# Expert block loads on the sync queue take their row offsets from an SBUF table through registers

A Trainium2 kernel in raw Bass, reviewed for correctness before it was run.

## The reference

~~~python
import numpy as np
import jax
import jax.numpy as jnp
def _softmax(x, axis=-1):
    return jax.nn.softmax(x, axis=axis)
def _gelu(x):
    return jax.nn.gelu(x, approximate=True)
def _silu(x):
    return jax.nn.silu(x)
def _sigmoid(x):
    return jax.nn.sigmoid(x)
def _layernorm(x, axis=-1, eps=1e-05):
    m = jnp.mean(x, axis=axis, keepdims=True)
    v = jnp.var(x, axis=axis, keepdims=True)
    return (x - m) / jnp.sqrt(v + eps)
def _scatter_add(tgt, idx, src, axis=0):
    return tgt.at[idx].add(src)
def _segment_sum(src, seg, n):
    return jax.ops.segment_sum(src, seg, n)
kernel_name = 'mk_vit_tower_d1_tok_img1024_r4_26cbeb'
def setup_inputs(seed: int=0):
    np.random.seed(seed)
    _w = jnp.asarray
    def _rec_inputs():
        import jax
        import jax.numpy as jnp
        _rk = jax.random.key(seed)
        x = -0.00016672 + 0.999947 * jax.random.normal(jax.random.fold_in(_rk, 1), (32, 3, 112, 112), jnp.float32)
        return x
    x = _rec_inputs()
    def _L0_tok_setup():
        import jax, jax.numpy as jnp
        import numpy as np
        IMG = 96
        P = 16
        C = 3
        D = 256
        B = 64
        key = jax.random.key(seed)
        kx, kw, kb = jax.random.split(key, 3)
        fan_in = C * P * P
        bound = 1.0 / np.sqrt(fan_in)
        x = jax.random.normal(kx, (B, C, IMG, IMG), dtype=jnp.float32)
        W = jax.random.uniform(kw, (D, fan_in), dtype=jnp.float32, minval=-bound, maxval=bound)
        b = jax.random.uniform(kb, (D,), dtype=jnp.float32, minval=-bound, maxval=bound)
        return {'x': x, 'W': W, 'b': b}
    _L0_tok_all = _L0_tok_setup()
    _L0_tok_in = {k: v for k, v in _L0_tok_all.items() if k in ('W', 'b')}
    del _L0_tok_all
    def _L0_attn_setup():
        import jax, jax.numpy as jnp
        import numpy as np
        import math
        N_EMBD = 256
        N_HEAD = 16
        HEAD_DIM = N_EMBD // N_HEAD // 2
        DEPTH = 1
        LAMBDA_INIT = 0.8 - 0.6 * math.exp(-0.3 * (DEPTH - 1))
        EPS = 1e-05
        key = jax.random.key(seed)
        ks = jax.random.split(key, 8)
        B, T, C = (4, 256, N_EMBD)
        x = jax.random.normal(ks[0], (B, T, C), dtype=jnp.float32)
        w_attn = jax.random.normal(ks[1], (C, 3 * C), dtype=jnp.float32) * (1.0 / math.sqrt(C))
        w_proj = jax.random.normal(ks[2], (C, C), dtype=jnp.float32) * (1.0 / math.sqrt(C))
        lambda_q1 = jax.random.normal(ks[3], (HEAD_DIM,), dtype=jnp.float32) * 0.1
        lambda_q2 = jax.random.normal(ks[4], (HEAD_DIM,), dtype=jnp.float32) * 0.1
        lambda_k1 = jax.random.normal(ks[5], (HEAD_DIM,), dtype=jnp.float32) * 0.1
        lambda_k2 = jax.random.normal(ks[6], (HEAD_DIM,), dtype=jnp.float32) * 0.1
        gamma = jnp.ones((2 * HEAD_DIM,), dtype=jnp.float32)
        return {'x': x, 'w_attn': w_attn, 'w_proj': w_proj, 'lambda_q1': lambda_q1, 'lambda_q2': lambda_q2, 'lambda_k1': lambda_k1, 'lambda_k2': lambda_k2, 'gamma': gamma}
    _L0_attn_all = _L0_attn_setup()
    _L0_attn_in = {k: v for k, v in _L0_attn_all.items() if k in ('w_attn', 'w_proj', 'lambda_q1', 'lambda_q2', 'lambda_k1', 'lambda_k2', 'gamma')}
    del _L0_attn_all
    def _L0_ffn_setup():
        import jax, jax.numpy as jnp
        import numpy as np
        DIM = 256
        MOE_HID = 128
        SHARED_HID = 512
        N_EXPERTS = 16
        TOP_K = 2
        NORM_TOPK_PROB = True
        key = jax.random.key(seed)
        ks = jax.random.split(key, 9)
        s = 0.02
        x = jax.random.normal(ks[0], (2, 256, DIM), dtype=jnp.float32)
        Wg = jax.random.normal(ks[1], (N_EXPERTS, DIM), dtype=jnp.float32) * s
        We_gate = jax.random.normal(ks[2], (N_EXPERTS, MOE_HID, DIM), dtype=jnp.float32) * s
        We_up = jax.random.normal(ks[3], (N_EXPERTS, MOE_HID, DIM), dtype=jnp.float32) * s
        We_down = jax.random.normal(ks[4], (N_EXPERTS, DIM, MOE_HID), dtype=jnp.float32) * s
        Ws_gate = jax.random.normal(ks[5], (SHARED_HID, DIM), dtype=jnp.float32) * s
        Ws_up = jax.random.normal(ks[6], (SHARED_HID, DIM), dtype=jnp.float32) * s
        Ws_down = jax.random.normal(ks[7], (DIM, SHARED_HID), dtype=jnp.float32) * s
        Wsg = jax.random.normal(ks[8], (1, DIM), dtype=jnp.float32) * s
        return {'x': x, 'Wg': Wg, 'We_gate': We_gate, 'We_up': We_up, 'We_down': We_down, 'Ws_gate': Ws_gate, 'Ws_up': Ws_up, 'Ws_down': Ws_down, 'Wsg': Wsg}
    _L0_ffn_all = _L0_ffn_setup()
    _L0_ffn_in = {k: v for k, v in _L0_ffn_all.items() if k in ('Wg', 'We_gate', 'We_up', 'We_down', 'Ws_gate', 'Ws_up', 'Ws_down', 'Wsg')}
    del _L0_ffn_all
    return {'x': x, 'L0_tok_W': _L0_tok_in['W'], 'L0_tok_b': _L0_tok_in['b'], 'L0_attn_w_attn': _L0_attn_in['w_attn'], 'L0_attn_w_proj': _L0_attn_in['w_proj'], 'L0_attn_lambda_q1': _L0_attn_in['lambda_q1'], 'L0_attn_lambda_q2': _L0_attn_in['lambda_q2'], 'L0_attn_lambda_k1': _L0_attn_in['lambda_k1'], 'L0_attn_lambda_k2': _L0_attn_in['lambda_k2'], 'L0_attn_gamma': _L0_attn_in['gamma'], 'L0_ffn_Wg': _L0_ffn_in['Wg'], 'L0_ffn_We_gate': _L0_ffn_in['We_gate'], 'L0_ffn_We_up': _L0_ffn_in['We_up'], 'L0_ffn_We_down': _L0_ffn_in['We_down'], 'L0_ffn_Ws_gate': _L0_ffn_in['Ws_gate'], 'L0_ffn_Ws_up': _L0_ffn_in['Ws_up'], 'L0_ffn_Ws_down': _L0_ffn_in['Ws_down'], 'L0_ffn_Wsg': _L0_ffn_in['Wsg']}
def reference(x, L0_tok_W, L0_tok_b, L0_attn_w_attn, L0_attn_w_proj, L0_attn_lambda_q1, L0_attn_lambda_q2, L0_attn_lambda_k1, L0_attn_lambda_k2, L0_attn_gamma, L0_ffn_Wg, L0_ffn_We_gate, L0_ffn_We_up, L0_ffn_We_down, L0_ffn_Ws_gate, L0_ffn_Ws_up, L0_ffn_Ws_down, L0_ffn_Wsg):
    import jax
    import jax.numpy as jnp
    def _L0_tok_ref(x, W, b):
        import jax, jax.numpy as jnp
        import numpy as np
        IMG = 96
        P = 16
        C = 3
        D = 256
        B = 64
        Bsz, Cc, H, Wd = x.shape
        gh, gw = (H // P, Wd // P)
        patches = x.reshape(Bsz, Cc, gh, P, gw, P).transpose(0, 2, 4, 1, 3, 5)
        patches = patches.reshape(Bsz, gh * gw, Cc * P * P)
        return jnp.einsum('bnf,df->bnd', patches, W) + b
    def _L0_attn_ref(x, w_attn, w_proj, lambda_q1, lambda_q2, lambda_k1, lambda_k2, gamma):
        import jax, jax.numpy as jnp
        import numpy as np
        import math
        N_EMBD = 256
        N_HEAD = 16
        HEAD_DIM = N_EMBD // N_HEAD // 2
        DEPTH = 1
        LAMBDA_INIT = 0.8 - 0.6 * math.exp(-0.3 * (DEPTH - 1))
        EPS = 1e-05
        B, T, C = x.shape
        H, hd = (N_HEAD, HEAD_DIM)
        qkv = x @ w_attn
        q, k, v = jnp.split(qkv, 3, axis=-1)
        q = q.reshape(B, T, 2 * H, hd).transpose(0, 2, 1, 3)
        k = k.reshape(B, T, 2 * H, hd).transpose(0, 2, 1, 3)
        v = v.reshape(B, T, H, 2 * hd).transpose(0, 2, 1, 3)
        q = q * hd ** (-0.5)
        att = jnp.einsum('bhtd,bhsd->bhts', q, k) * (1.0 / math.sqrt(hd))
        causal = jnp.tril(jnp.ones((T, T), dtype=bool))
        att = jnp.where(causal, att, -jnp.inf)
        att = jax.nn.softmax(att, axis=-1)
        lam1 = jnp.exp(jnp.sum(lambda_q1 * lambda_k1))
        lam2 = jnp.exp(jnp.sum(lambda_q2 * lambda_k2))
        lambda_full = lam1 - lam2 + LAMBDA_INIT
        att = att.reshape(B, H, 2, T, T)
        att = att[:, :, 0] - lambda_full * att[:, :, 1]
        out = jnp.einsum('bhts,bhsd->bhtd', att, v)
        rms = jax.lax.rsqrt(jnp.mean(out * out, axis=-1, keepdims=True) + EPS)
        out = out * rms * gamma
        out = (1.0 - LAMBDA_INIT) * out
        out = out.transpose(0, 2, 1, 3).reshape(B, T, C)
        return out @ w_proj
    def _L0_ffn_ref(x, Wg, We_gate, We_up, We_down, Ws_gate, Ws_up, Ws_down, Wsg):
        import jax, jax.numpy as jnp
        import numpy as np
        DIM = 256
        MOE_HID = 128
        SHARED_HID = 512
        N_EXPERTS = 16
        TOP_K = 2
        NORM_TOPK_PROB = True
        B, S, D = x.shape
        xt = x.reshape(-1, D)
        gates = jax.nn.softmax(xt @ Wg.T, axis=-1)
        scores, inds = jax.lax.top_k(gates, TOP_K)
        if NORM_TOPK_PROB:
            scores = scores / jnp.sum(scores, axis=-1, keepdims=True)
        g = jnp.einsum('td,ehd->teh', xt, We_gate)
        u = jnp.einsum('td,ehd->teh', xt, We_up)
        h = jax.nn.silu(g) * u
        y_all = jnp.einsum('teh,edh->ted', h, We_down)
        y_sel = jnp.take_along_axis(y_all, inds[:, :, None], axis=1)
        y = jnp.sum(y_sel * scores[:, :, None], axis=1)
        shared = jax.nn.silu(xt @ Ws_gate.T) * (xt @ Ws_up.T) @ Ws_down.T
        y = y + jax.nn.sigmoid(xt @ Wsg.T) * shared
        return y.reshape(B, S, D)
    h = _L0_tok_ref(x, L0_tok_W, L0_tok_b)
    h = h + _L0_attn_ref(_layernorm(h, axis=-1), L0_attn_w_attn, L0_attn_w_proj, L0_attn_lambda_q1, L0_attn_lambda_q2, L0_attn_lambda_k1, L0_attn_lambda_k2, L0_attn_gamma)
    h = h + _L0_ffn_ref(_layernorm(h, axis=-1), L0_ffn_Wg, L0_ffn_We_gate, L0_ffn_We_up, L0_ffn_We_down, L0_ffn_Ws_gate, L0_ffn_Ws_up, L0_ffn_Ws_down, L0_ffn_Wsg)
    return h
_drawn_inputs = setup_inputs
def setup_inputs(seed=0):
    import zlib
    import numpy as np
    out = dict(_drawn_inputs(seed))
    spreads = {'L0_attn_gamma': (1.0, 0.2)}
    factors = {'L0_attn_lambda_q1': 3.704,
     'L0_attn_lambda_q2': 6.018,
     'L0_attn_lambda_k1': 7.092,
     'L0_ffn_Wg': 6.968,
     'L0_ffn_We_gate': 6.686,
     'L0_ffn_We_up': 6.469,
     'L0_ffn_We_down': 6.463,
     'L0_ffn_Ws_gate': 4.851,
     'L0_ffn_Ws_up': 4.825,
     'L0_ffn_Ws_down': 4.817,
     'L0_ffn_Wsg': 8.0}
    for name, (base, spread) in spreads.items():
        noise = np.random.default_rng([zlib.crc32(name.encode()), seed]).standard_normal(out[name].shape)
        drawn = base * np.exp(spread * noise) if base else spread * noise
        out[name] = jnp.asarray(drawn.astype(out[name].dtype))
    for name, factor in factors.items():
        out[name] = (out[name] * factor).astype(out[name].dtype)
    return out
~~~

## The kernel before

This version passed the check below.

Parts that the change does not touch are left out, as marked.

~~~python
import math
from contextlib import ExitStack
import concourse.bass as bass
from concourse import mybir
F32 = mybir.dt.float32
F32R = mybir.dt.float32r
BF16 = mybir.dt.bfloat16
I32 = mybir.dt.int32
U32 = mybir.dt.uint32
ALU = mybir.AluOpType
ACT = mybir.ActivationFunctionType
AX = mybir.AxisListType
IMAGES, S, D, PIX = 32, 49, 256, 768
TOK = IMAGES * S
TT = 2 * S
NT = TOK // TT
WTP = 3
KP = PIX // 128
KD = D // 128
HP = 8
VW = 34
VN = 64
SLOT = 64
JT = SLOT + S
IC = JT + 1
NVX = 3
PARTS = 6
QPART = (0, 0, 1, 1, 0, 2)
KPART = (0, 1, 0, 1, 2, 0)
GI = 8
GRP = GI * S
NGRP = TOK // GRP
HALVES = 2 * IMAGES
NQK = 4 * NGRP
FIRST_QK = 6
E, TOPK, HID, SH_HID = 16, 2, 128, 512
BLK = 128
BX = 8
NBLK = (TOK * TOPK + E * (BLK - 1)) // BLK
ROW = D + 1
PADROW = 1 << 20
SH = 8 * S
NSH = TOK // SH
SB = SH_HID // 128
EGU = E * KD * 2 * HID
WE = EGU + E * D
SGU = SB * KD * 2 * HID
WSH = SGU + SB * D
STG = 1024
WSTG = 512
YG = 2
EPS = 1e-5
LAMBDA_INIT = 0.8 - 0.6
BIG = -1e30
C_ID = 0
C_UP = C_ID + 128
C_ONE = C_UP + 128
C_SEL = C_ONE + 128
C_MASK = C_SEL + 128
C_RESET = C_MASK + S
C_IOTA = C_RESET + E * NT
C_BLK = C_IOTA + E
C_TOK = C_BLK + NBLK
C_END = C_TOK + TOPK * NT
def constants():
# ... lines 66 to 74 left out
    c[:, C_IOTA:C_IOTA + E] = np.arange(E)
    c[:, C_BLK:C_BLK + NBLK] = np.arange(NBLK)
    k, i = np.divmod(np.arange(TOPK * NT), NT)
    c[:, C_TOK:C_TOK + TOPK * NT] = k * TOK + i * TT + p[:, None]
    return c
def build(nc, xt, wt, tb, wa, wp, gam, lam, wg, we, wsh, cst, out):
    ctx = ExitStack()
    with ctx:
        V, A, T, G, SP = nc.vector, nc.scalar, nc.tensor, nc.gpsimd, nc.sync
        def sem(name):
            return ctx.enter_context(nc.semaphore(name))
        def bc(ap, shape):
            return ap.broadcast_to(shape)
        slots_x = nc.dram_tensor("slots_x", (NBLK * BLK, ROW), F32, kind="Internal").ap()
        picked = nc.dram_tensor("picked", (TOPK * TOK, D), F32, kind="Internal").ap()
        floor = (nc.sbuf_base + 31) // 32 * 32
        ceiling = nc.sbuf_usable_end // 32 * 32
        class Zone:
            def __init__(self, start, end):
                self.at, self.end = start, end
            def take(self, name, shape, dt=F32):
                size = 2 if dt == BF16 else 4
                for n in shape[1:]:
                    size *= n
                t = nc.alloc_sbuf_tensor_at(name, shape, dt, offset=self.at)
                self.at += (size + 31) // 32 * 32
                assert self.at <= self.end, (name, self.at - self.end)
                return t
        kept = Zone(floor, ceiling)
        keep = kept.take
        cs = keep("cs", [128, C_END])
        ident = cs[:, C_ID:C_ID + 128]
        h = keep("h", [TT, NT, D])
        fc = Zone(kept.at, ceiling)
        xr = [fc.take(f"xr{n}", [128, KP, TT]) for n in range(3)]
        x_h = [fc.take(f"x_h{n}", [128, KP, TT], F32R) for n in range(3)]
        hn2x = keep("hn2x", [TT, NT, ROW])
        assert fc.at <= kept.at
        ids = keep("ids", [TT, TOPK, NT], U32)
        logits = keep("logits", [TT, NT, E + 1])
        mx8 = keep("mx8", [TT, NT, 8])
        ix8 = keep("ix8", [TT, NT, 8], U32)
        slot_u = keep("slot_u", [TT, TOPK, NT], U32)
        w1 = keep("w1", [TT, NT])
        w2 = keep("w2", [TT, NT])
        sig = keep("sig", [TT, NT])
        woff = keep("woff", [1, NBLK // BX + 1, 2 * BX], I32)
        one_bf = keep("one_bf", [128, 128], BF16)
        up_bf = keep("up_bf", [128, 128], BF16)
        euler = keep("euler", [TT, NT])
        inverse_euler = keep("inverse_euler", [TT, NT])
        shared = Zone(kept.at, ceiling)
        fa = Zone(shared.at, ceiling)
        hn2T_h = shared.take("hn2T_h", [128, KD, IMAGES * SLOT], F32R)
        hn2T_l = shared.take("hn2T_l", [128, KD, IMAGES * SLOT], F32R)
        hT_h = fa.take("hT_h", [128, KD, IMAGES, SLOT], F32R)
        hT_l = fa.take("hT_l", [128, KD, IMAGES, SLOT], F32R)
        over = Zone(shared.at, ceiling)
        Qs = [shared.take("Qs0", [112, 2 * HP, GRP], BF16)]
        Ks = [shared.take("Ks0", [112, 2 * HP, GRP], BF16)]
        wsh_h = over.take("wsh_h", [128, WSH], F32R)
        wsh_raw = Zone(over.at, ceiling).take("wsh_raw", [128, WSH])
        wsh_l = over.take("wsh_l", [128, WSH], F32R)
        assert over.at <= shared.at
        early = Zone(shared.at, ceiling)
        ea = early.take
        fb = Zone(early.at, ceiling)
        Qs.append(ea("Qs1", [112, 2 * HP, GRP], BF16))
        Ks.append(ea("Ks1", [112, 2 * HP, GRP], BF16))
        wraw = fb.take("wraw", [128, KP * D])
        war = fb.take("war", [128, KD, 3 * D])
        x_l = [fb.take(f"x_l{n}", [128, KP, TT], F32R) for n in range(3)]
        wpr = fb.take("wpr", [128, 2, D])
        wpg = fb.take("wpg", [128, 2, D])
        assert fb.at <= early.at
        wa_h = ea("wa_h", [128, KD, 3 * D], F32R)
        wa_l = ea("wa_l", [128, KD, 3 * D], F32R)
        wp_h = ea("wp_h", [128, 2, D], F32R)
        wp_l = ea("wp_l", [128, 2, D], F32R)
        wg_sb = ea("wg_sb", [128, KD, E + 1])
        gam_sb = ea("gam_sb", [128, 1])
        lam_sb = ea("lam_sb", [128, 4, 8])
        lamt = ea("lamt", [128, 2, 8])
# ... lines 158 to 181 left out
        PT = [ea(f"PT{n}", [JT, 4, IC]) for n in range(2)]
# ... lines 183 to 202 left out
        h2T = ea("h2T", [128, KD, TT])
        late = Zone(shared.at, ceiling)
        la = late.take
        sgl = la("sgl", [128, SH])
# ... lines 207 to 209 left out
        we_h = la("we_h", [128, EGU], F32R)
        we_raw = Zone(late.at, ceiling).take("we_raw", [128, EGU])
        we_l = la("we_l", [128, EGU], F32R)
        ma = Zone(late.at, ceiling).take
        we_d = la("we_d", [128, E * D])
        ixf = ma("ixf", [TT, TOPK, NT])
        oh = ma("oh", [TT, TOPK, E, NT])
        both = ma("both", [TT, E, NT], BF16)
        cuminc = ma("cuminc", [TT, E, NT])
        cnt = ma("cnt", [TT, E], I32)
        cnts = ma("cnts", [TT, E], I32)
        nblk = ma("nblk", [TT, E])
        cumb = ma("cumb", [TT, E])
        base = ma("base", [TT, E])
        slotf = ma("slotf", [TT, E, NT])
        slot2 = ma("slot2", [TT, E, NT])
        ecmp = ma("ecmp", [1, NBLK, E], BF16)
        slotr = ma("slotr", [TT, TOPK, NT])
        esum = ma("esum", [1, NBLK])
        eid = ma("eid", [1, NBLK // BX, BX])
        dl = ma("dl", [TT, NT])
        ed = ma("ed", [TT, NT])
        ed1 = ma("ed1", [TT, NT])
        ez = ma("ez", [TT, NT])
        ez1 = ma("ez1", [TT, NT])
        ba = Zone(kept.at, shared.at).take
        bx = [ba(f"bx{n}", [BLK, ROW]) for n in range(BX)]
        bxT_h = [ba(f"bxT_h{n}", [128, KD, BLK], F32R) for n in range(4)]
        bxT_l = [ba(f"bxT_l{n}", [128, KD, BLK], F32R) for n in range(4)]
        bsg = [ba(f"bsg{n}", [BLK, HID]) for n in range(2)]
        bh = [ba(f"bh{n}", [BLK, HID]) for n in range(2)]
        bhT = [ba(f"bhT{n}", [HID, BLK]) for n in range(2)]
        by = [ba(f"by{n}", [BLK, D]) for n in range(BX)]
        bid = [ba(f"bid{n}", [BLK, 1], U32) for n in range(BX)]
        ya = Zone(shared.at, ceiling).take
        yt = [ya(f"yt{n}", [TT, TOPK, YG, D]) for n in range(NT // YG)]
        bank = [ctx.enter_context(nc.psum_tensor(f"bank{n}", [128, 512], F32)) for n in range(4)]
        pair = ctx.enter_context(nc.psum_tensor("pair", [128, 2, 512], F32))
        bank += [pair[:, n, :] for n in range(2)]
        bank += [ctx.enter_context(nc.psum_tensor(f"bank{n}", [128, 512], F32)) for n in (6, 7)]
# ... lines 250 to 265 left out
        lam_a, lam_b, lam_c, lam_d, lam_e = (sem(f"lam_{n}") for n in "abcde")
        v_made, v_kept = sem("v_made"), sem("v_kept")
        qk_made, part0, rest1, part1, part2 = (sem(n) for n in ("qk_made", "part0", "rest1", "part1", "part2"))
        q_stacked, k_stacked = ([sem(f"{m}_stacked{n}") for n in range(2)] for m in "qk")
        vx_made = sem("vx_made")
        scored, maxed, centred, turned, exped, weighed = (
            sem(n) for n in ("scored", "maxed", "centred", "turned", "exped", "weighed"))
        raw_kept, rz_done, on_done, att_done = (
            sem(n) for n in ("raw_kept", "rz_done", "on_done", "att_done"))
        sq_done, ms_done, ms2_done, ln_done, r0_done, newton = (
            sem(n) for n in ("sq_done", "ms_done", "ms2_done", "ln_done", "r0_done", "newton"))
        ao_done, ao_turned, aT_hi, aT_lo, projected = (
            sem(n) for n in ("ao_done", "ao_turned", "aT_hi", "aT_lo", "projected"))
        h2_done, st2_done, mv2_done, ve2_done, rs2_done = (
            sem(n) for n in ("h2_done", "st2_done", "mv2_done", "ve2_done", "rs2_done"))
        hn2_done, hn2_turned, h2T_done, h2T_hi, h2T_lo = (
            sem(n) for n in ("hn2_done", "hn2_turned", "h2T_done", "h2T_hi", "h2T_lo"))
        gated, logit_done = sem("gated"), sem("logit_done")
        topped = sem("topped")
        gate_diff, slots_known, eids_known, weights_known, routing = (
            sem(n) for n in ("gate_diff", "slots_known", "eids_known", "weights_known", "routing"))
        chosen = sem("chosen")
        counted, e_exp = sem("counted"), sem("e_exp")
        scattered, ids_moved = sem("scattered"), sem("ids_moved")
        wsh_in, we_in, wd_in = sem("wsh_in"), [sem(f"we_in{n}") for n in range(EGU // (2 * STG))], sem("wd_in")
        wsh_hi, wsh_lo, w_hi, w_lo = (sem(n) for n in ("wsh_hi", "wsh_lo", "w_hi", "w_lo"))
        sh_g, sh_u, sh_silu, sh_h, sh_hi, sh_lo, sh_y, sh_acc = (
            sem(n) for n in ("sh_g", "sh_u", "sh_silu", "sh_h", "sh_hi", "sh_lo", "sh_y", "sh_acc"))
        bx_in = [sem(f"bx_in{n}") for n in range(BX)]
        b_turned, b_hi, b_lo, b_gu, b_silu, b_h, b_hturned, b_hT, b_y, b_ykept = (
            sem("b_" + n) for n in ("turned", "hi", "lo", "gu", "silu", "h", "hturned", "hT", "y", "ykept"))
        by_out = [sem(f"by_out{n}") for n in range(BX)]
        id_kept = sem("id_kept")
        y_in = [sem(f"y_in{n}") for n in range(NT // YG)]
        y_scaled, pool_sum, pool_fin = sem("y_scaled"), sem("pool_sum"), sem("pool_fin")
        part_sum, fin_done, fin_out = sem("part_sum"), sem("fin_done"), sem("fin_out")
        def need(eng, s, value):
            if isinstance(value, int) and value <= 0:
                return
            eng.wait_ge(s, value)
        NG, NS = EGU // STG, WSH // WSTG
        DOWN_LAG = 5
        NU = NSH * SB
        assert NU == NT and NG * 2 == NU
        def pipeline(eng, steps, count, mod, lead, lag, peel, begin=None):
            def turn(b, q):
                if begin and q == 0:
                    begin(b)
                for ahead, step in steps:
                    if isinstance(b, int) and not 0 <= b + ahead < count:
                        continue
                    step(b + ahead, (q + ahead) % mod)
            for b in range(-lead, peel):
                turn(b, b % mod)
            with eng.Fori(peel // mod, count // mod - 1) as t:
                for q in range(mod):
                    turn(mod * t + q, q)
            for b in range(count - mod, count + lag):
                turn(b, b % mod)
        def blocks(eng, steps, begin=None):
            pipeline(eng, steps, NBLK, BX, 2, 2, BX, begin)
        DRAINED = 5
        FIRST_SPLIT = 7
        FIN_DVE, FIN_POOL = (0, 1, 3, 4, 6), (2, 5, 7)
        QK_STEP = {7: 0, 8: 1, 9: 2, 10: 3, 13: 4, 14: 5}
        def tile_at(u, lag):
            t, r = divmod(u - lag, 4)
            return t if r == 0 and 0 <= t < NT else None
        def image_at(u, lag):
            i, r = divmod(u - lag, 2)
            return i if r == 0 and 0 <= i < IMAGES else None
# ... lines 337 to 339 left out
        LAST = 4 * (NT - 1) + 24
# ... lines 341 to 346 left out
        def _(sp):
# ... lines 348 to 354 left out
            sp.dma_start(bias[:], tb.broadcast_to([TT, D])).then_inc(bias_in, 16)
            load_x(2)
            sp.dma_start(cs[:], cst).then_inc(cst_in, 16)
            sp.dma_start(war[:], wa).then_inc(wa_in, 16)
            sp.dma_start(gam_sb[:], gam).then_inc(small_in, 16)
            sp.dma_start(lam_sb[:], lam.broadcast_to([128, 4, 8])).then_inc(small_in, 16)
            sp.dma_start(wg_sb[:], wg).then_inc(small_in, 16)
            sp.dma_start(wpr[:], wp).then_inc(wp_in, 16)
            def stack(g, d):
                m, r = divmod(d, PARTS)
                if d == 0 and g == 1:
                    sp.wait_ge(embedded, NT)
                    sp.wait_ge(wa_lo, 1)
                    sp.wait_ge(wp_lo, 1)
                if d == 0:
                    need(sp, scored, 2 * GI * (g - 1))
                if r == 0:
                    sp.wait_ge(part2, 4 * g + m + 1)
                    sp.wait_ge(part1, 4 * g + m + 1)
                    sp.wait_ge(part0, 4 * g + m + 1)
                part = (QPART, KPART)[m // 2][r]
                at_row = SLOT * (m % 2) + 8 * r
                sp.dma_start((Qs, Ks)[m // 2][g % 2][at_row:at_row + 8, :, :],
                             parts[:, m, part, :]).then_inc((q_stacked, k_stacked)[m // 2][g % 2], 16)
            for g in range(NGRP):
                for d in range(4 * PARTS):
                    stack(g, d)
            sp.wait_ge(scored, 2 * GI * (NGRP - 1))
            sp.dma_start(wsh_raw[:], wsh).then_inc(wsh_in, 16)
            sp.wait_ge(logit_done, NT)
            sp.wait_ge(h2T_lo, NT)
            sp.wait_ge(padded, 16 * NT // 2)
            for n in range(NG // 2):
                cols = slice(n * 2 * STG, (n + 1) * 2 * STG)
                sp.dma_start(we_raw[:, cols], we[:, cols]).then_inc(we_in[n], 16)
            def load_block(b):
                if b >= BX:
                    sp.wait_ge(b_turned, b - BX + 1)
                    sp.wait_ge(id_kept, b - BX + 1)
                sp.dma_start(bx[b % BX][:], slots_x[b * BLK:(b + 1) * BLK, :]).then_inc(bx_in[b % BX], 16)
            sp.wait_ge(eids_known, 3)
            sp.wait_ge(weights_known, 2)
            sp.wait_ge(slots_known, 1)
            sp.dma_start(we_d[:], we[:, EGU:]).then_inc(wd_in, 16)
            sp.wait_ge(sh_u, NU)
            sp.wait_ge(scattered, 16 * TOPK * NT)
            for b in range(NBLK):
                load_block(b)
            for q in range(BX):
                sp.wait_ge(by_out[q], 16 * NBLK // BX)
            for g in FIN_DVE:
                for k in range(TOPK):
                    row0 = k * TOK + g * YG * TT
                    sp.dma_start(yt[g][:, k], picked[row0:row0 + YG * TT, :].rearrange("(t p) d -> p t d", t=YG)).then_inc(y_in[g], 16)
            for n, g in enumerate(FIN_DVE):
                sp.wait_ge(fin_done, YG * (n + 1))
                sp.dma_start(out[g * YG * TT:(g + 1) * YG * TT, :].rearrange("(t p) d -> p t d", t=YG),
                             h[:, g * YG:(g + 1) * YG, :]).then_inc(fin_out, 16)
            sp.wait_ge(fin_out, 16 * NT // YG)
        @block.gpsimd
        def _(pool):
            G.memset(eps_1[:], EPS).then_inc(pool_init, 1)
            G.memset(euler[:], math.e).then_inc(pool_init, 1)
            G.memset(inverse_euler[:], 1.0 / math.e).then_inc(pool_init, 1)
            G.memset(half_neg[:], -0.5).then_inc(pool_init, 1)
            G.memset(three[:], 3.0).then_inc(pool_init, 1)
            G.memset(pad[:, 0:D], 0.0).then_inc(pool_init, 1)
            G.memset(pad[:].bitcast(U32)[:, D:ROW], PADROW).then_inc(pool_init, 1)
            G.memset(woff[:], 0).then_inc(pool_init, 1)
            for n in range(2):
                G.memset(raw[n][:], 1.0).then_inc(pool_init, 1)
            for n in range(NVX):
                G.memset(vx[n][:], 0.0).then_inc(pool_init, 1)
            for n in range(2):
                G.memset(Sm[n][:, :, :, S:SLOT], BIG).then_inc(pool_init, 1)
# ... lines 430 to 453 left out
            def normalise(i):
# ... lines 455 to 457 left out
                G.tensor_tensor(on[:].rearrange("p b m d -> p (b m) d"), raw[b][:].rearrange("p b m n -> p (b m) n")[:, :, 0:16],
                                bc(rz[b][:].rearrange("p b m j -> p (b m j)").unsqueeze(2), [128, 2 * HP, 16]), ALU.mult).then_inc(on_done, 1)
            def difference(i):
                pool.wait_ge(on_done, i + 1)
# ... lines 462 to 466 left out
            def squares(t):
                pool.wait_ge(att_done, 2 * t + 2)
                need(pool, ms_done, t)
                G.tensor_tensor(sq[:], att_of(t), att_of(t), ALU.mult).then_inc(sq_done, 1)
            def head_norm(t):
                pool.wait_ge(r0_done, t + 1)
                G.tensor_tensor(nt1[:], r0[:], r0[:], ALU.mult).then_inc(newton, 1)
                pool.wait_ge(newton, 4 * t + 1)
                G.tensor_tensor(nt2[:], nt1[:], ms2[:], ALU.mult).then_inc(newton, 1)
                pool.wait_ge(newton, 4 * t + 2)
                G.tensor_tensor(nt3[:], three[:], nt2[:], ALU.subtract).then_inc(newton, 1)
                pool.wait_ge(newton, 4 * t + 3)
                need(pool, ao_done, t)
                G.tensor_tensor(rr[:], r0[:], nt3[:], ALU.mult).then_inc(newton, 1)
                pool.wait_ge(newton, 4 * t + 4)
                need(pool, ao_turned, t)
                G.tensor_tensor(ao[:].rearrange("p i h d -> p (i h) d"), att_of(t),
                                bc(rr[:].unsqueeze(2), [128, 2 * HP, 16]), ALU.mult).then_inc(ao_done, 1)
            def h2_inverse_root(t):
                pool.wait_ge(mv2_done, t + 1)
# ... lines 487 to 490 left out
            def h2_low(t):
                pool.wait_ge(h2T_hi, t + 1)
                tok = slice(t * TT, (t + 1) * TT)
                G.tensor_tensor(hn2T_l[:, :, tok], h2T[:], hn2T_h[:, :, tok].bitcast(F32), ALU.subtract).then_inc(h2T_lo, 1)
            padx = slots_x.rearrange("(n p r) d -> n p r d", p=128, r=5)
            def pad_rows(n):
                G.dma_start(padx[n:n + 1].rearrange("a p r d -> (a p) r d"), pad[:].unsqueeze(1).broadcast_to([128, 5, ROW])).then_inc(padded, 16)
# ... lines 498 to 532 left out
            for k in range(TOPK):
# ... lines 534 to 537 left out
                for i in range(NT):
                    G.indirect_dma_start(out=slots_x, out_offset=bass.IndirectOffsetOnAxis(ap=slot_u[:, k, i:i + 1], axis=0),
                                         in_=hn2x[:, i, :], in_offset=None).then_inc(scattered, 16)
            pool.wait_ge(sh_u, NU)
            def keep_id(b):
                q = b % BX
                pool.wait_ge(bx_in[q], 16 * (b // BX + 1))
                need(pool, by_out[q], 16 * (b // BX))
                G.tensor_copy(bid[q][:], bx[q][:].bitcast(U32)[:, D:ROW]).then_inc(id_kept, 1)
            ID_LEAD = 4
            for b in range(ID_LEAD):
                keep_id(b)
            for b in range(NBLK):
                if b + ID_LEAD < NBLK:
                    keep_id(b + ID_LEAD)
                q = b % BX
                pool.wait_ge(b_ykept, b + 1)
                pool.wait_ge(id_kept, b + 1)
                G.indirect_dma_start(out=picked, out_offset=bass.IndirectOffsetOnAxis(ap=bid[q][:], axis=0),
                                     in_=by[q][:], in_offset=None, bounds_check=TOPK * TOK - 1, oob_is_err=False).then_inc(by_out[q], 16)
            pool.wait_ge(sh_acc, NT)
            for n in range(len(FIN_POOL) * YG):
                g, q = FIN_POOL[n // YG], n % YG
                t = g * YG + q
                row = h[:, t:t + 1, :].rearrange("p a n -> p (a n)")
                pool.wait_ge(y_scaled, 2 * n + 1)
                G.tensor_tensor(row, yt[g][:, 0, q, :], row, ALU.add).then_inc(pool_sum, 1)
                pool.wait_ge(pool_sum, n + 1)
                pool.wait_ge(y_scaled, 2 * n + 2)
                G.tensor_tensor(row, yt[g][:, 1, q, :], row, ALU.add).then_inc(pool_fin, 1)
        @block.scalar
        def _(act):
# ... lines 570 to 646 left out
            SILU_AT = {70: 0, 72: 1, 73: 2, 76: 3, 81: 4}
            HIGH_AT = {72: 0, 73: 1, 75: 2, 77: 3}
# ... lines 649 to 729 left out
            def block_hT(b, q):
                par = q % 2
                act.wait_ge(b_hturned, b + 1)
                need(act, b_y, b - 1)
                A.activation(bhT[par][:], bank[4 + par][:, 0:BLK], ACT.Copy).then_inc(b_hT, 1)
            blocks(act, [(2, block_hi), (0, block_silu), (-1, block_hT)])
            for q in range(BX):
                act.wait_ge(by_out[q], 16 * NBLK // BX)
            for g in FIN_POOL:
                for k in range(TOPK):
# ... lines 740 to 753 left out
        def _(dve):
# ... lines 755 to 768 left out
            def setup(i):
                if i == 1:
                    dve.wait_ge(small_in, 48)
                    V.tensor_tensor(lamt[:], lam_sb[:, 0:2, :], lam_sb[:, 2:4, :], ALU.mult).then_inc(lam_a, 1)
                    dve.wait_ge(lam_a, 1)
                    V.tensor_reduce(lam2[:], lamt[:], AX.X, ALU.add).then_inc(lam_b, 1)
# ... lines 775 to 777 left out
                if i == 2:
                    dve.wait_ge(wp_in, 16)
                    V.tensor_scalar(wpg[:], wpr[:], gam_sb[:], (1.0 - LAMBDA_INIT) / 2, ALU.mult, ALU.mult).then_inc(wp_g, 1)
                if i == 5:
                    dve.wait_ge(lam_c, 1)
# ... lines 783 to 787 left out
                if i == 6:
                    dve.wait_ge(cst_in, 16)
                    V.tensor_copy(sel_bf[:], cs[:, C_SEL:C_SEL + 128]).then_inc(init_done, 1)
                    V.tensor_copy(mask_bf[:], bc(cs[:, C_MASK:C_MASK + S].unsqueeze(1), [128, 8, S])).then_inc(init_done, 1)
                if i == 7:
                    V.tensor_copy(one_bf[:], cs[:, C_ONE:C_ONE + 128]).then_inc(init_done, 1)
                    V.tensor_copy(up_bf[:], cs[:, C_UP:C_UP + 128]).then_inc(init_done, 1)
                if i == NT + 1:
                    dve.wait_ge(x_lo, NT)
                    V.tensor_copy(ids[:].rearrange("p k i -> p (k i)"), cs[0:TT, C_TOK:C_TOK + TOPK * NT]).then_inc(ids_made, 1)
                    V.tensor_copy(hn2x[:].bitcast(U32)[:, :, D], cs[0:TT, C_TOK:C_TOK + NT]).then_inc(ids_made, 1)
            def embed_out(i):
                b = i % 2
# ... lines 801 to 807 left out
            def norm(i):
                b = i % 2
                dve.wait_ge(h_root, i + 1)
                need(dve, hn_turned, i - 1)
                V.tensor_scalar(hn[b][:], h_of(i), mv1[b][:, 0:1], rs1[b][:], ALU.subtract, ALU.mult).then_inc(hn_done, 1)
            def keep_lo(i):
                dve.wait_ge(hT_hi, i + 1)
# ... lines 815 to 817 left out
            def qk_rest(n, where):
                dve.wait_ge(part0, n + 1)
                need(dve, part2, n)
                V.scalar_tensor_tensor(rest[:].rearrange("p (a s) -> p a s", a=GI), images_of(where), 0.125 if n % 4 < 2 else 1.0,
                                       parts[:, n % 4, 0, :].rearrange("p (a s) -> p a s", a=GI),
                                       ALU.mult, ALU.subtract).then_inc(rest1, 1)
            def step(i):
                if 0 <= i - 3 < NT:
# ... lines 826 to 846 left out
            def shared_hidden(v):
# ... lines 848 to 850 left out
                need(dve, sh_lo, v)
                V.tensor_tensor(hs[:], sgl[:], bank[(2 * v + 1) % 4][:, 0:SH], ALU.mult).then_inc(sh_h, 1)
            def shared_low(v):
                dve.wait_ge(sh_hi, v + 1)
                need(dve, sh_y, 4 * (v // SB - 1))
                V.tensor_tensor(hs_l[v // SB % 2][:, v % SB, :], hs[:], hs_h[v // SB % 2][:, v % SB, :].bitcast(F32), ALU.subtract).then_inc(sh_lo, 1)
            HIDDEN_AT = {71: 0, 73: 1, 74: 2, 76: 3}
            LOW_AT = {72: 0, 74: 1, 75: 2, 77: 3}
# ... lines 859 to 863 left out
            def slot(u):
# ... lines 865 to 876 left out
                if (t := tile_at(u, 15)) is not None:
                    dve.wait_ge(rs2_done, t + 1)
                    V.tensor_scalar(hn2x[:, t, 0:D], h_of(t), mv2[:, 0:1], rs2[:], ALU.subtract, ALU.mult).then_inc(hn2_done, 1)
                if u < HALVES:
                    centre(u)
# ... lines 882 to 890 left out
                if (t := tile_at(u, 8)) is not None:
# ... lines 892 to 894 left out
                    need(dve, newton, 4 * t - 2)
                    V.tensor_scalar(ms2[:], ms[:], 1.0 / 16.0, EPS, ALU.mult, ALU.add).then_inc(ms2_done, 1)
                if u in LOW_AT:
                    shared_low(LOW_AT[u])
# ... lines 899 to 910 left out
            done = [0]
            def link(ins):
                done[0] += 1
                ins.then_inc(routing, 1)
                dve.wait_ge(routing, done[0])
            V.tensor_tensor(dl[:], mx8[:, :, 1], mx8[:, :, 0], ALU.subtract).then_inc(gate_diff, 1)
            link(V.tensor_copy(ixf[:], ix8[:, :, 0:TOPK].rearrange("p i k -> p k i")))
            iota = cs[0:TT, C_IOTA:C_IOTA + E]
            for k in range(TOPK):
                link(V.tensor_tensor(oh[:, k], bc(iota.unsqueeze(2), [TT, E, NT]), bc(ixf[:, k:k + 1, :], [TT, E, NT]), ALU.is_equal))
            V.tensor_tensor(both[:], oh[:, 0], oh[:, 1], ALU.add).then_inc(chosen, 1)
            shared_hidden(DRAINED - 1)
            dve.wait_ge(counted, 1)
            tot = bank[7][0:TT, 0:E * NT]
            link(V.tensor_tensor_scan(cuminc[:].rearrange("p e i -> p (e i)"), cs[0:TT, C_RESET:C_RESET + E * NT], tot, 0.0, ALU.mult, ALU.add))
            link(V.tensor_scalar(cnt[:], cuminc[:, :, NT - 1], float(BLK - 1), None, ALU.add))
            link(V.tensor_tensor(cuminc[:].rearrange("p e i -> p (e i)"), cuminc[:].rearrange("p e i -> p (e i)"), tot, ALU.subtract))
            link(V.tensor_scalar(cnts[:], cnt[:], 7, None, ALU.logical_shift_right))
            link(V.tensor_copy(nblk[:], cnts[:]))
            link(V.tensor_tensor_scan(cumb[:], cs[0:TT, C_ONE:C_ONE + E], nblk[:], 0.0, ALU.mult, ALU.add))
            shared_low(DRAINED - 1)
            link(V.tensor_tensor(base[:], cumb[:], nblk[:], ALU.subtract))
            link(V.tensor_tensor(slotf[:].rearrange("p e i -> p (e i)"), bank[6][0:TT, 0:E * NT], cuminc[:].rearrange("p e i -> p (e i)"), ALU.add))
            link(V.scalar_tensor_tensor(slot2[:], bc(base[:].unsqueeze(2), [TT, E, NT]), float(BLK), slotf[:], ALU.mult, ALU.add))
            for k in range(TOPK):
                link(V.tensor_tensor(slotf[:], oh[:, k], slot2[:], ALU.mult))
                link(V.tensor_reduce(slotr[:, k], slotf[:].rearrange("p e i -> p i e"), AX.X, ALU.add))
            V.tensor_copy(slot_u[:], slotr[:]).then_inc(slots_known, 1)
            shared_hidden(DRAINED)
            link(V.tensor_tensor(ecmp[:], bc(cumb[0:1, :].unsqueeze(1), [1, NBLK, E]),
                                 bc(cs[0:1, C_BLK:C_BLK + NBLK].unsqueeze(2), [1, NBLK, E]), ALU.is_le))
            link(V.tensor_reduce(esum[:], ecmp[:], AX.X, ALU.add))
            link(V.tensor_scalar(eid[:].rearrange("p a b -> p (a b)"), esum[:], float(E - 1), None, ALU.min))
            shared_low(DRAINED)
            nq = NBLK // BX
            V.tensor_scalar(woff[:, 0:nq, 0:BX], eid[:], float(KD * 2 * HID), None, ALU.mult).then_inc(eids_known, 1)
            V.tensor_scalar(woff[:, 1:nq + 1, BX:BX + 2], eid[:, :, BX - 2:BX], float(D), None, ALU.mult).then_inc(eids_known, 1)
            V.tensor_scalar(woff[:, 0:nq, BX + 2:2 * BX], eid[:, :, 0:BX - 2], float(D), None, ALU.mult).then_inc(eids_known, 1)
            dve.wait_ge(e_exp, 2)
            link(V.tensor_scalar(ed1[:], ed[:], 1.0, None, ALU.add))
            link(V.reciprocal(w1[:], ed1[:]))
            V.tensor_tensor(w2[:], w1[:], ed[:], ALU.mult).then_inc(weights_known, 1)
            link(V.tensor_scalar(ez1[:], ez[:], 1.0, None, ALU.add))
            V.reciprocal(sig[:], ez1[:]).then_inc(weights_known, 1)
            shared_hidden(DRAINED + 1)
            shared_low(DRAINED + 1)
            def split_expert(n):
                dve.wait_ge(w_hi, n + 1)
                V.tensor_tensor(we_l[:, n * STG:(n + 1) * STG], we_raw[:, n * STG:(n + 1) * STG], we_h[:, n * STG:(n + 1) * STG].bitcast(F32),
                                ALU.subtract).then_inc(w_lo, 1)
            dve.wait_ge(weights_known, 2)
            dve.wait_ge(padded, 16 * NT // 2)
            def shared_down(t):
                dve.wait_ge(sh_y, t + 1)
                V.scalar_tensor_tensor(h_of(t), bank[4 + t % 2][0:TT, 0:D], sig[:, t:t + 1], h_of(t),
                                       ALU.mult, ALU.add).then_inc(sh_acc, 1)
            for v in range(DRAINED, NU + DOWN_LAG):
                if DRAINED + 2 <= v < NU:
                    shared_hidden(v)
                    shared_low(v)
                if 0 <= v - FIRST_SPLIT < NG:
                    split_expert(v - FIRST_SPLIT)
                shared_down(v - DOWN_LAG)
            def block_lo(b, q):
                dve.wait_ge(b_hi, b + 1)
                V.tensor_tensor(bxT_l[q % 4][:].rearrange("p k t -> p (k t)"), bank[q % 2][:, 0:D],
                                bxT_h[q % 4][:].rearrange("p k t -> p (k t)").bitcast(F32), ALU.subtract).then_inc(b_lo, 1)
            def block_h(b, q):
                par = q % 2
                dve.wait_ge(b_silu, b + 1)
                need(dve, b_hturned, b - 1)
                V.tensor_tensor(bh[par][:], bsg[par][:], bank[2 + par][:, HID:2 * HID], ALU.mult).then_inc(b_h, 1)
            def block_keep(b, q):
                dve.wait_ge(b_y, b + 1)
# ... lines 985 to 988 left out
            for n in range(len(FIN_DVE) * YG):
                g, q = FIN_DVE[n // YG], n % YG
                t = g * YG + q
                dve.wait_ge(y_in[g], 32)
                V.scalar_tensor_tensor(h_of(t), yt[g][:, 0, q, :], w1[:, t:t + 1], h_of(t), ALU.mult, ALU.add).then_inc(part_sum, 1)
                dve.wait_ge(part_sum, n + 1)
                V.scalar_tensor_tensor(h_of(t), yt[g][:, 1, q, :], w2[:, t:t + 1], h_of(t), ALU.mult, ALU.add).then_inc(fin_done, 1)
        @block.tensor
        def _(pe):
# ... lines 998 to 1124 left out
            SHARED_AT = {66: (0, 0), 67: (0, 1), 69: (1, 0), 70: (1, 1), 71: (2, 0), 72: (2, 1), 73: (3, 0), 75: (3, 1), 76: (4, 0), 79: (4, 1)}
# ... lines 1126 to 1150 left out
            def shared_down(t):
                c, tt = divmod(t, SB)
                rows = slice(tt * TT, (tt + 1) * TT)
                pe.wait_ge(sh_lo, SB * c + SB)
                need(pe, sh_acc, t - 1)
                product(bank[4 + t % 2][0:TT, 0:D], [(hs_h[c % 2][:, b, rows], hs_l[c % 2][:, b, rows],
                                                      wsh_h[:, SGU + b * D:SGU + (b + 1) * D], wsh_l[:, SGU + b * D:SGU + (b + 1) * D])
                                                     for b in range(SB)]).then_inc(sh_y, 1)
# ... lines 1159 to 1169 left out
            def block_turn(b, q):
                par = q % 2
                pe.wait_ge(bx_in[q], 2 * b + 16 - 2 * q)
                need(pe, b_lo, b - 1)
                for k in range(KD):
                    last = T.transpose(bank[par][:, k * BLK:(k + 1) * BLK], bx[q][:, k * 128:(k + 1) * 128], ident)
                last.then_inc(b_turned, 1)
            offsets = [T.alloc_register(f"offset{n}") for n in range(2 * BX)]
            at = [None] * (2 * BX)
            def expert_weights(b):
                T.load(offsets, woff[:].rearrange("p a n -> p (a n)")[0:1, bass.ds(2 * b, 2 * BX)])
                for n in range(2 * BX):
                    low, high = (0, (E - 1) * KD * 2 * HID) if n < BX else (0, (E - 1) * D)
                    at[n] = T.snap(offsets[n], min_val=low, max_val=high)
            def block_gu(b, q):
                par = q % 2
                e = at[q]
                pe.wait_ge(b_lo, b + 1)
                need(pe, b_h, b - 1)
                product(bank[2 + par][:, 0:2 * HID], [(bxT_h[q % 4][:, k, :], bxT_l[q % 4][:, k, :],
                                                       we_h[:, bass.ds(e + k * 2 * HID, 2 * HID)],
                                                       we_l[:, bass.ds(e + k * 2 * HID, 2 * HID)])
                                                      for k in range(KD)]).then_inc(b_gu, 1)
            def block_hturn(b, q):
# ... lines 1194 to 1196 left out
                if isinstance(b, int) and b < 2:
                    pe.wait_ge(sh_acc, NT - 1 + b)
                T.transpose(bank[4 + par][:, 0:BLK], bh[par][:], ident).then_inc(b_hturned, 1)
            def block_down(b, q):
                par = q % 2
                e = at[BX + (q + 2) % BX]
                pe.wait_ge(b_hT, b + 1)
                need(pe, b_ykept, b - 1)
                T.matmul(bank[6 + par][:, 0:D], bhT[par][:], we_d[:, bass.ds(e, D)], start=True, stop=True).then_inc(b_y, 1)
            blocks(pe, [(2, block_turn), (0, block_gu), (-1, block_hturn), (-2, block_down)], begin=expert_weights)
def kernel(**inputs):
# ... lines 1208 to 1212 left out
    P_, G_ = 16, 7
# ... lines 1214 to 1221 left out
    arrays = {
# ... lines 1223 to 1227 left out
        "gam": np.tile(a["L0_attn_gamma"], HP).reshape(128, 1),
# ... lines 1229 to 1236 left out
    aps = [nc.dram_tensor(k, v.shape, mb.dt.from_np(v.dtype), kind="ExternalInput").ap() for k, v in arrays.items()]
    aps.append(nc.dram_tensor("out", (TOK, D), F32, kind="ExternalOutput").ap())
# ... lines 1239 to 1242 left out
~~~

## The change

The loads of the 128-row expert blocks from `slots_x` should no longer have their source rows fixed at build time. The vector engine writes a table `rows` of 40 row offsets. The sync engine reads eight of them at a time into registers and issues each load at the offset held there. The table currently holds the identity order, so the data moved stays the same while the load path becomes address-driven.

~~~diff
--- before.py
+++ after.py
@@ -118,8 +118,9 @@
         w1 = keep("w1", [TT, NT])
         w2 = keep("w2", [TT, NT])
         sig = keep("sig", [TT, NT])
         woff = keep("woff", [1, NBLK // BX + 1, 2 * BX], I32)
+        rows = keep("rows", [1, NBLK], I32)
         one_bf = keep("one_bf", [128, 128], BF16)
         up_bf = keep("up_bf", [128, 128], BF16)
         euler = keep("euler", [TT, NT])
         inverse_euler = keep("inverse_euler", [TT, NT])
@@ -297,8 +298,9 @@
         by_out = [sem(f"by_out{n}") for n in range(BX)]
         id_kept = sem("id_kept")
         y_in = [sem(f"y_in{n}") for n in range(NT // YG)]
         y_scaled, pool_sum, pool_fin = sem("y_scaled"), sem("pool_sum"), sem("pool_fin")
+        rows_known = sem("rows_known")
         part_sum, fin_done, fin_out = sem("part_sum"), sem("fin_done"), sem("fin_out")
         def need(eng, s, value):
             if isinstance(value, int) and value <= 0:
                 return
@@ -386,13 +388,20 @@
             sp.wait_ge(padded, 16 * NT // 2)
             for n in range(NG // 2):
                 cols = slice(n * 2 * STG, (n + 1) * 2 * STG)
                 sp.dma_start(we_raw[:, cols], we[:, cols]).then_inc(we_in[n], 16)
+            regs = [SP.alloc_register(f"row{n}") for n in range(BX)]
+            at = [None] * BX
+            sp.wait_ge(rows_known, 1)
             def load_block(b):
                 if b >= BX:
                     sp.wait_ge(b_turned, b - BX + 1)
                     sp.wait_ge(id_kept, b - BX + 1)
-                sp.dma_start(bx[b % BX][:], slots_x[b * BLK:(b + 1) * BLK, :]).then_inc(bx_in[b % BX], 16)
+                if b % BX == 0:
+                    SP.load(regs, rows[0:1, b:b + BX])
+                    for n in range(BX):
+                        at[n] = SP.snap(regs[n], min_val=0, max_val=(NBLK - 1) * BLK)
+                sp.dma_start(bx[b % BX][:], slots_x[bass.ds(at[b % BX], BLK), :]).then_inc(bx_in[b % BX], 16)
             sp.wait_ge(eids_known, 3)
             sp.wait_ge(weights_known, 2)
             sp.wait_ge(slots_known, 1)
             sp.dma_start(we_d[:], we[:, EGU:]).then_inc(wd_in, 16)
@@ -942,8 +951,9 @@
             link(V.tensor_reduce(esum[:], ecmp[:], AX.X, ALU.add))
             link(V.tensor_scalar(eid[:].rearrange("p a b -> p (a b)"), esum[:], float(E - 1), None, ALU.min))
             shared_low(DRAINED)
             nq = NBLK // BX
+            V.tensor_scalar(rows[:], cs[0:1, C_BLK:C_BLK + NBLK], float(BLK), None, ALU.mult).then_inc(rows_known, 1)
             V.tensor_scalar(woff[:, 0:nq, 0:BX], eid[:], float(KD * 2 * HID), None, ALU.mult).then_inc(eids_known, 1)
             V.tensor_scalar(woff[:, 1:nq + 1, BX:BX + 2], eid[:, :, BX - 2:BX], float(D), None, ALU.mult).then_inc(eids_known, 1)
             V.tensor_scalar(woff[:, 0:nq, BX + 2:2 * BX], eid[:, :, 0:BX - 2], float(D), None, ALU.mult).then_inc(eids_known, 1)
             dve.wait_ge(e_exp, 2)
~~~

## The check

The check is the build for the chip, then a run in the instruction-level simulator with its race detector on. The run must end, and the outputs must be finite and agree with the reference within bounds. The ways it can end:

A. it passes
B. a data race: two accesses to the same memory (SBUF, PSUM or DRAM) that nothing orders, a PSUM bank conflict among them
C. a semaphore race: a wait that different increments can meet, or an increment or clear that is not ordered with a wait and can change what the wait sees
D. deadlock or hang: instructions wait on each other for ever, whether the build finds the cycle, the simulator stops, or the run times out
E. NaN or inf turns up in an output or on the way
F. wrong values: finite, but they differ from the reference by more than the check allows
G. a read of memory that was never written or still holds another tile's data, or an access out of bounds
H. the build refuses the kernel: no space, an operand or instruction that the hardware rules do not allow, or a check of the builder such as low-precision accumulation
I. the chip stops the program with an error

## The review, before the run

**Values.** `NBLK = (3136 + 2032) // 128 = 40`, which is five turns of `BX = 8`. `cs[0:1, C_BLK:C_BLK + NBLK]` holds 0..39, and multiplying by `float(BLK)` gives 0..4992, exact in fp32 and int32. An fp32 input with an I32 output is the form the `woff` writes already use. The largest slice is rows 4992..5119 of 5120, and the snap bound `(NBLK - 1) * BLK` is 4992. Safe.

**Table `rows`.** There is one writer, the new `V.tensor_scalar(rows[:], ...)`. DVE already waited on `cst_in` in `setup(6)`, and it reads the same `cs` slice for `ecmp`. The only reader is `SP.load(regs, rows[0:1, b:b + BX])`, behind `sp.wait_ge(rows_known, 1)`. One increment meets one wait, and the table is never rewritten, so the loads at b = 8, 16, 24 and 32 need no further order. The last load reads columns 32..39 of 40.

**Aliasing.** `rows` takes 160 bytes in `kept`, after the `fc` overlay has closed over `hn2x`. `shared`, `early`, `late`, `ba` and `ya` all start from later marks, so they shift together by a multiple of 32. The relations tested by `fb.at <= early.at` and `over.at <= shared.at` are unchanged. No zone covers `rows`.

**Deadlock.** The new wait stands after the `we_raw` transfers are issued and before `sp.wait_ge(eids_known, 3)`. SP issues nothing between the two. DVE writes `rows` just before the three `eids_known` increments, so any run that met the old wait meets the new one first.

**Registers.** SP has no `Fori` here; the loop is unrolled. At each `b % BX == 0` the registers are reloaded and freshly snapped, so all eight `at` entries are replaced before use. The previous eight DMAs come earlier in the same instruction stream. PE uses the same load-and-snap pattern with 16 registers. SP needs eight plus address temporaries, with a multiply by the 257-element row pitch.

**DRAM order.** All of `slots_x` is written before the first load: `padded` is awaited at 128, then `scattered` at 16·2·16 = 512. Even if the dynamic read counts as the whole tensor, no writer remains unordered.

**Reuse of `bx`.** The waits on `b_turned` and `id_kept` at `b - BX + 1` are kept ahead of each reload. Each load still adds 16 to `bx_in[b % BX]`. PE waits for `2 * b + 16 - 2 * q`, which is 16·(j+1) for b = 8j+q, and Pool waits for the same count. The first loads still follow `sp.wait_ge(sh_u, NU)`, which protects the `hn2T` bytes under the `ba` zone.

**Names.** `rows` inside PE's `shared_down` is local to that function. `at` and `regs` belong to SP's function. The visible DVE body assigns no `rows` at function level, so the closure reaches the tensor.

**Semaphores.** About 120 are visible, with more in omitted lines. One more should stay below the 256 on the core that the Trainium skill overview states, of which some are reserved.

**Numerics.** Offsets are integers and equal the old static ones, so every block receives the same bytes.

**Least trusted place.** SBUF space deserves the least trust. By the visible sizes, `kept` is about 40.2 KB, `shared` adds 57.9 KB, and the `late` chain, whose `we_d` covers the `ma` tensors, adds about 110 KB if the omitted lines hold `hs`, `hs_h` and `hs_l`. The end of that chain is near 208 KB, the 160 bytes of the new table included. `ceiling` is not shown, so the `take` assertion is the one check that cannot be closed completely. The second doubt is whether the builder accepts SP register loads and a register-offset DRAM source, though nothing shown forbids either.

Chances: A 0.87, B 0.02, C 0.01, D 0.02, E 0.005, F 0.015, G 0.01, H 0.045, I 0.005.

Forecast: A

## The result

The version passed the check.

## An earlier try

An earlier version of this change read memory that it had not written, or went out of bounds:

~~~text
RuntimeError: Attempt to read data for sbuf tensor rows_180 (id: 137) accessed memory that's potentially conflicting with
  - we_d_165 (line 99, 
~~~

From that version to this one:

~~~diff
--- before.py
+++ after.py
@@ -113,18 +113,19 @@
         ids = keep("ids", [TT, TOPK, NT], U32)
         logits = keep("logits", [TT, NT, E + 1])
         mx8 = keep("mx8", [TT, NT, 8])
         ix8 = keep("ix8", [TT, NT, 8], U32)
         slot_u = keep("slot_u", [TT, TOPK, NT], U32)
         w1 = keep("w1", [TT, NT])
         w2 = keep("w2", [TT, NT])
         sig = keep("sig", [TT, NT])
         woff = keep("woff", [1, NBLK // BX + 1, 2 * BX], I32)
+        rows = keep("rows", [1, NBLK], I32)
         one_bf = keep("one_bf", [128, 128], BF16)
         up_bf = keep("up_bf", [128, 128], BF16)
         euler = keep("euler", [TT, NT])
         inverse_euler = keep("inverse_euler", [TT, NT])
         shared = Zone(kept.at, ceiling)
         fa = Zone(shared.at, ceiling)
         hn2T_h = shared.take("hn2T_h", [128, KD, IMAGES * SLOT], F32R)
         hn2T_l = shared.take("hn2T_l", [128, KD, IMAGES * SLOT], F32R)
         hT_h = fa.take("hT_h", [128, KD, IMAGES, SLOT], F32R)
@@ -220,19 +221,18 @@
         cnts = ma("cnts", [TT, E], I32)
         nblk = ma("nblk", [TT, E])
         cumb = ma("cumb", [TT, E])
         base = ma("base", [TT, E])
         slotf = ma("slotf", [TT, E, NT])
         slot2 = ma("slot2", [TT, E, NT])
         ecmp = ma("ecmp", [1, NBLK, E], BF16)
         slotr = ma("slotr", [TT, TOPK, NT])
         esum = ma("esum", [1, NBLK])
-        rows = ma("rows", [1, NBLK], I32)
         eid = ma("eid", [1, NBLK // BX, BX])
         dl = ma("dl", [TT, NT])
         ed = ma("ed", [TT, NT])
         ed1 = ma("ed1", [TT, NT])
         ez = ma("ez", [TT, NT])
         ez1 = ma("ez1", [TT, NT])
         ba = Zone(kept.at, shared.at).take
         bx = [ba(f"bx{n}", [BLK, ROW]) for n in range(BX)]
         bxT_h = [ba(f"bxT_h{n}", [128, KD, BLK], F32R) for n in range(4)]
~~~

## Which parts matter

Each of these was run through the same check:

- the change without its part at lines 394 to 394 (from `sp.dma_start(bx[b % BX][:], slots_x[b * BLK:(b + 1) * BLK, :]).then_in`) of the kernel before: passed the check

## Why

The version passes because the offset table now lives in bytes that nothing else uses for the rest of the kernel, and because the offsets in it equal the old fixed ones.

**Where `rows` lives.** This is the place where the earlier try failed. That try took the table with `rows = ma("rows", [1, NBLK], I32)`, and this version takes it with `rows = keep("rows", [1, NBLK], I32)`. Those two lines are the whole difference between the versions, and the outcome went from a refused read to a pass.

The zone `ma` is opened by `ma = Zone(late.at, ceiling).take`. The very next line, `we_d = la("we_d", [128, E * D])`, takes the same bytes from `late`. `we_d` is 16 · 256 · 4 = 16384 bytes per partition. The `ma` tensors in front of the old `rows` add up as follows:

- `ixf` is 128, `oh` 2048, `both` 512 and `cuminc` 1024.
- The five [TT, E] tables are 320, `slotf` and `slot2` 2048 together.
- `ecmp` is 1280, `slotr` 128 and `esum` 160.

That is 7648 bytes, so the old table lay at 7648 to 7808 of `we_d`, on partition 0.

**Why the waits did not save the earlier try.** In SP's code order, `sp.wait_ge(rows_known, 1)` comes first, then `sp.dma_start(we_d[:], we[:, EGU:])`. Only after that comes `for b in range(NBLK)`, with `SP.load(regs, rows[0:1, b:b + BX])` at b = 0, 8, 16, 24 and 32. All five reads follow the issue of the transfer that reuses the bytes. The semaphore shows that the table was written; it does not keep it alive. The tool text names exactly this pair, `rows_180` and `we_d_165`. The other `ma` tensors are protected by the waits on `eids_known`, `weights_known` and `slots_known` in front of the `we_d` load, because their last uses on DVE come before those increments, and DVE has by then waited on `counted` and `e_exp` for the uses on PE and Pool. `woff`, which PE reads through its block loop, was already in `kept`.

**Why `kept` is safe.** `fc` is closed by `assert fc.at <= kept.at` before `rows` is taken. `shared` starts at the later `kept.at`, `early`, `late` and `ya` start at marks within `shared`, and `ba` is `Zone(kept.at, shared.at)`. No overlay reaches back over the table. The build accepted the extra 160 bytes.

**Values.** `rows` is 0..39 times 128, so 0..4992, exact in fp32 and int32. Registers are loaded and snapped again whenever `b % BX == 0`, so each of the eight `at` entries belongs to the current turn. Loading and snapping only at b = 0 would repeat blocks 0 to 7 in every turn, and the rows of `picked` that belong to the other blocks would never be written (not run).

**Counts.** `rows_known` gets one increment for one wait. DVE raises it before the three `eids_known` increments that SP already needed, so no cycle is added. Each load still adds 16 to `bx_in[b % BX]`. With b = 8j + q, PE's `2 * b + 16 - 2 * q` is 16(j + 1).

**The run with a part left out.** Without the part at line 394 the loads use the fixed rows again, and that run passed too. It shows that the table write, the new wait and the register allocation do no harm by themselves. It does not test the placement, since no load then reads `rows`.

**Not settled.** The table is the identity, so no run shows the loads with reordered or repeated rows.

## On a chip

No chip run is shown. The pass leaves open how the sync queue behaves with a register-held source row and what the added register loads cost. The completion counts should carry over: the Trainium skill's DMA: Bandwidth & Descriptors page says that only the full increment of 16 means the data has landed, and the code keeps one load in flight per `bx_in` semaphore through the waits on `b_turned` and `id_kept`.

## The review in hindsight

The forecast was right. The step that decided it is in the aliasing paragraph: `rows` is taken from `kept` after the `fc` overlay closes, the later zones start above it, and "No zone covers `rows`."

The earlier try broke on the lifetime of the table. For this version the review closed that point by address, which is a sound argument here because no other tensor shares the bytes. It did not set the five `SP.load` reads against `sp.dma_start(we_d[:], we[:, EGU:])`, which stands in front of all of them. Doing so would also have shown why the table could not share the bytes of `we_d`.

Of its other counts, these hold: 40 blocks, a largest offset of 4992, one increment for `rows_known`, and 16(j + 1) on `bx_in`. The doubts about space and about SP register loads were fairly marked as open, and the run closed both.

## What to carry to other kernels

When a table in SBUF is read through registers inside a loop, its life lasts to the last register load, not to the wait that announces it. Place it outside every zone that is refilled before that load, list the writes on every engine and queue that land on its bytes, and check that each later one waits until the last load has finished. A semaphore that says a table was written says nothing about whether it is still there. Check, too, that the registers are loaded and snapped again each turn, because the values held are those of the last load.
